# A change to a kernel

A Trainium2 kernel in raw Bass. Each change is traced through the code before it is run; then its result is given, and at the end why.

## The inputs

From the reference program:

~~~python
kernel_name = 'mk_decoder_postln_d1_seqx_r8_6158b8'
~~~

The reference program's inputs, by name, type and shape:

~~~text
x: float32 [32, 64, 128]
ctx_1024: float32 [32, 64, 128]
L0_attn_in_proj_w: float32 [384, 128]
L0_attn_in_proj_b: float32 [384]
L0_attn_out_proj_w: float32 [128, 128]
L0_attn_out_proj_b: float32 [128]
L0_xattn_Wq: float32 [128, 128]
L0_xattn_bq: float32 [128]
L0_xattn_Wk: float32 [128, 128]
L0_xattn_bk: float32 [128]
L0_xattn_Wv: float32 [128, 128]
L0_xattn_bv: float32 [128]
L0_xattn_Wo: float32 [128, 128]
L0_xattn_bo: float32 [128]
L0_ffn_sW1: float32 [1, 128, 512]
L0_ffn_sb1: float32 [1, 512]
L0_ffn_sW2: float32 [1, 512, 128]
L0_ffn_sb2: float32 [1, 128]
L0_ffn_rW1: float32 [15, 128, 256]
L0_ffn_rb1: float32 [15, 256]
L0_ffn_rW2: float32 [15, 256, 128]
L0_ffn_rb2: float32 [15, 128]
L0_ffn_gW: float32 [128, 15]
L0_ffn_gb: float32 [15]
~~~

## The kernel

This version passes the check below. Parts that the changes do not touch are left out, as marked.

~~~python
from contextlib import ExitStack
import concourse.bass as bass
from concourse import mybir
F32 = mybir.dt.float32
I32 = mybir.dt.int32
BF16 = mybir.dt.bfloat16
ALU = mybir.AluOpType
ACT = mybir.ActivationFunctionType
AX_X = mybir.AxisListType.X
P = 128
E = 128
S, B = 32, 64
T = S * B
NG = T // P
NC = 4
D = 8
# ... lines 17 to 23 stand in the diff
C_HG = 128
C_H4 = 132
C_N2 = 136
# ... lines 27 to 31 left out
NE = 15
FE = 256
NX = NE + 2
TOPK = 3
EW = FE + 2 * E + 2
ROOM = T + P
NT = TOPK * T // P + NE
NT += -NT % 4
NB = 8
XW = E + 2
ROWS = NE * ROOM + P
# ... lines 43 to 45 left out
def build(nc, x_t, x_n, ctx_t, w_pack, c_pack, b_col, b_row, e_w, e_b2, g_w, g_b, k_row, dst_rows, out):
# ... lines 47 to 52 left out
    x_srt = nc.dram_tensor("x_srt", [ROWS, XW], F32).ap()
    y_tok = nc.dram_tensor("y_tok", [NT * P + TOPK * T, E], F32).ap()
    with ExitStack() as ctx:
        def sb(name, shape, dt=F32):
            return ctx.enter_context(nc.sbuf_tensor(name, shape, dt))
        def sem(name):
            return ctx.enter_context(nc.semaphore(name))
        psum = ctx.enter_context(nc.psum_tensor("psum", [P, 8 * 512], F32))
        bank = [psum[:, 512 * i:512 * i + 512] for i in range(8)]
# ... lines 62 to 88 left out
        kv = sb("kv", [P, 2, NP, E])
        vx = sb("vx", [P, NP, 8, 2, 16])
# ... lines 91 to 93 left out
        res2 = sb("res2", [P, 2, 4, E])
# ... lines 95 to 99 left out
        gw = sb("gw", [P, NE])
        gb = sb("gb", [P, NE])
        kr = sb("kr", [P, K_END])
        dst = sb("dst", [P, NG * TOPK + NT], I32)
        tri = sb("tri", [P, P], BF16)
        ones = sb("ones", [P, P], BF16)
# ... lines 106 to 109 left out
        carry = sb("carry", [P, NC + 1, NE], BF16)
        rank = sb("rank", [P, 4, NE])
        sel = sb("sel", [P, 4 * TOPK, NE])
        idx = sb("idx", [P, NT], I32)
        slot = sb("slot", [P, NG * TOPK], mybir.dt.uint32)
        cnt = sb("cnt", [P, NE])
# ... lines 116 to 125 left out
        oh = sb("oh", [P, 4, TOPK, NE])
        gates = sb("gates", [P, NG, NE + 1])
# ... lines 128 to 133 left out
        k4_room = k4[:, :, :, :].rearrange("p a b c -> p (a b c)")
        vm_room = vm[:, :, :].rearrange("p b e -> p (b e)")
        orT = qm_room[:, 0:1024].rearrange("p (a b) -> p a b", a=2)
        x1T = xn[:, :, :].rearrange("p (c g) e -> p c (g e)", c=NC)
        km = qm_room[:, 1024:2048].rearrange("p (a h b) -> p a h b", a=2, h=4)
# ... lines 139 to 144 stand in the diff
        x2 = pay[:, :, 0, 0:E]
        qn = res2
        acc = xT[:, :].rearrange("p (g e) -> p g e", e=E)
# ... lines 148 to 152 left out
        x2T = ctxT
        gT = kv_room[0:NE + 1, 3072:4096].rearrange("p (a b) -> p a b", a=2)
        xn_room = xn[:, :, :].rearrange("p g e -> p (g e)")
        hb = xn_room[:, 0:2048].rearrange("p (a b c) -> p a b c", a=2, b=2)
        big = k4_room[0:1, 3072:3072 + NT * NE]
        stage = kv_room[:, 0:5 * EW].rearrange("p (a b) -> p a b", a=5)
        xin = k4_room[:, 0:NB * XW].rearrange("p (a b) -> p a b", a=NB)
        o = NB * XW
        xinT = k4_room[:, o:o + 2 * P].rearrange("p (a b) -> p a b", a=2)
        o += 2 * P
        hl = k4_room[:, o:o + 4 * P].rearrange("p (a f b) -> p a f b", a=2, f=2)
        o += 4 * P
        yl = k4_room[:, o:o + NB * E].rearrange("p (a b) -> p a b", a=NB)
        ident = cst[:, C_ID:C_ID + P]
        m_n2 = cst[:, C_N2:C_N2 + 2]
        m_h2 = cst[:, C_H2:C_H2 + 2]
        m_hg = cst[:, C_HG:C_HG + 4]
        m_h4 = cst[:, C_H4:C_H4 + 4]
# ... lines 171 to 179 left out
        s_vn = sem("s_vn")
# ... lines 181 to 204 left out
        s_x2T = sem("s_x2T")
        s_lg = sem("s_lg")
        s_lgs = sem("s_lgs")
# ... lines 208 to 211 left out
        s_slot = sem("s_slot")
        s_pay = sem("s_pay")
        s_scat = sem("s_scat")
        s_cnt = sem("s_cnt")
# ... lines 216 to 232 left out
        s_gT = sem("s_gT")
        s_acc = sem("s_acc")
# ... lines 235 to 250 left out
        s_cqp = sem("s_cqp")
        s_cq = sem("s_cq")
        s_cqst = [sem(f"s_cqst{c}") for c in range(NC)]
# ... lines 254 to 259 stand in the diff
        s_ex2 = sem("s_ex2")
        s_recip2 = sem("s_recip2")
        s_pn2 = sem("s_pn2")
# ... lines 263 to 265 left out
        s_on = sem("s_on")
# ... lines 267 to 269 left out
        s_orT = sem("s_orT")
        s_y2 = sem("s_y2")
        s_xb2 = sem("s_xb2")
        s_ln2 = sem("s_ln2")
# ... lines 274 to 285 left out
        def _(sp):
# ... lines 287 to 292 left out
            for c in range(NC):
                sp.wait_ge(s_vn, c + 1)
# ... lines 295 to 341 left out
            for i in range(NP + 1):
                if i < NP:
                    sp.wait_ge(s_on, i + 1)
# ... lines 345 to 348 left out
                if i >= 1:
# ... lines 350 to 352 left out
                    sp.dma_start(orow[:, (i - 1) % 8, :], by_row(o_scr)[:, i - 1, :]).then_inc(s_orl[(i - 1) // 4], 16)
            sp.wait_ge(s_rtc, 6)
            sp.dma_start(x_srt[NE * ROOM:ROWS, :], pad[:, :]).then_inc(s_fill, 16)
            sp.wait_ge(s_ends, 1)
            for e in range(0, NE, 4):
# ... lines 358 to 360 left out
                for j in range(k):
                    sp.dma_start(x_srt[bass.ds(ends_of[j], P), :], pad[:, :]).then_inc(s_fill, 16)
            sp.wait_ge(s_fill, 16 * (NE + 1))
            sp.wait_ge(s_scat, 16 * NG * TOPK)
            sp.wait_ge(s_tab, 1)
            for t in range(NT):
# ... lines 367 to 372 left out
                sp.dma_start(xin[:, t % NB, :], x_srt[bass.ds(row_of[t % 4], P), :]).then_inc(s_xin[t % NB], 16)
# ... lines 374 to 386 left out
        def _(pe):
            pe.wait_ge(s_const, 48)
            def proj_v(c):
                pe.wait_ge(s_xT[c], 16)
                if c >= 2:
                    pe.wait_ge(s_vn, c - 1)
                for j in range(4):
                    g = 4 * c + j
                    mm = pe.matmul(bank[6 + c % 2][:, E * j:E * j + E], xT[:, P * g:P * g + P], w[:, W_V:W_V + E],
                                   start=True, stop=True)
                mm.then_inc(s_vproj, 1)
# ... lines 398 to 411 left out
            def scores(g):
# ... lines 413 to 417 left out
                for b in range(4):
                    o = 128 * j + 32 * b
                    mm = pe.matmul(bank[2 + g % 2][:, 128 * b:128 * b + 128], qm[:, c % 2, 4 * j + b, :],
                                   k4[:, c % 2, :, o:o + 32], start=(b == 0), stop=False, skip_group_check=True)
                mm.then_inc(s_sc, 1)
            def subtract_max(g):
                pe.wait_ge(s_mb, g + 1)
                pe.matmul(bank[2 + g % 2][:, :], neg_id[:, :], mb[:, g % 2, :].unsqueeze(2).broadcast_to([P, 16, 32]),
                          start=False, stop=True, skip_group_check=True).then_inc(s_sub, 1)
            def weighted(g):
# ... lines 428 to 431 left out
                for b in range(4):
                    mm = pe.matmul(bank[4 + g % 2][:, 128 * b:128 * b + 128], vm[:, 4 * g + b, :],
                                   pt[:, g % 2, 128 * b:128 * b + 128], start=True, stop=True)
                mm.then_inc(s_u, 1)
# ... lines 436 to 441 stand in the diff
                for h in range(4):
                    mm = pe.matmul(bank[6 + c % 2][:, E * j:E * j + E], u[:, h, :], wom[:, h, :],
                                   start=(h == 0), stop=(h == 3))
                mm.then_inc(s_y, 1)
            def proj_ctx(c):
# ... lines 447 to 449 left out
                for j in range(4):
                    g = 4 * i + j
                    mm = pe.matmul(bank[0][:, E * j:E * j + E], ctxT[:, P * g:P * g + P],
                                   w[:, (X_K, X_V)[h]:(X_K, X_V)[h] + E], start=True, stop=True)
                mm.then_inc(s_ckp, 1)
            def x1_turned(c):
                pe.wait_ge(s_x1, 4 * c + 4)
                for j in range(4):
                    mm = pe.transpose(bank[6 + c % 2][:, P * j:P * j + P], res[:, c % 2, j, :], ident)
                mm.then_inc(s_x1t, 1)
            def proj_cq(c):
                pe.wait_ge(s_x1T, c + 1)
                for j in range(4):
                    mm = pe.matmul(bank[6 + c % 2][:, E * j:E * j + E], x1T[:, c, P * j:P * j + P],
                                   w[:, X_Q:X_Q + E], start=True, stop=True)
                mm.then_inc(s_cqp, 1)
            pe.wait_ge(s_xT[0], 16)
            proj_q(0)
# ... lines 468 to 474 stand in the diff
                    scores(0)
                if i < NG:
                    subtract_max(i)
# ... lines 478 to 487 left out
                if i in CTX_STEPS:
                    proj_ctx(CTX_STEPS.index(i))
# ... lines 490 to 494 left out
                    proj_cq(i // 4 - 2)
            def kq_turned(p):
                pe.wait_ge(s_kvl[p // 4], 256)
                pe.wait_ge(s_cql[p // 2], 64)
                if p >= 1:
                    pe.wait_ge(s_km, p)
                pe.transpose(bank[4][:, 0:P], kv[:, 0, p, :], ident)
# ... lines 502 to 507 stand in the diff
                    for n in range(2):
                        o = 256 * (h % 2)
                        mm = pe.matmul(bank[2 * (p % 2) + h // 2][64 * n:64 * n + 64, o:o + 256],
                                       km[:, p % 2, h, 64 * n:64 * n + 64], q4[:, p % 2, :, 64 * n:64 * n + 64],
                                       start=(h % 2 == 0), stop=False, skip_group_check=True)
                mm.then_inc(s_sc2, 1)
            def subtract_max2(p):
                pe.wait_ge(s_m2, p + 1)
                for k in range(2):
                    mm = pe.matmul(bank[2 * (p % 2) + k], neg_id[:, :], m2[:, p % 2, :].unsqueeze(1).broadcast_to([P, 8, B]),
                                   start=False, stop=True, skip_group_check=True)
                mm.then_inc(s_sub2, 1)
            def weighted2(p):
# ... lines 521 to 523 left out
                    pe.wait_ge(s_ot, p)
                for j in range(8):
                    mm = pe.matmul(bank[6][32 * (j % 4):32 * (j % 4) + 32, 128 * (j // 4):128 * (j // 4) + 128],
# ... lines 527 to 537 stand in the diff
                pe.wait_ge(s_ot, p + 1)
                if p >= 1:
                    pe.wait_ge(s_on, p)
                for j in range(2):
                    for h in range(2):
                        o = P * j + B * h
                        mm = pe.matmul(bank[7][0:64, P * j:P * j + P], ut[:, p % 2, o:o + B], id_h2[:, h, :],
                                       start=(h == 0), stop=(h == 1))
# ... lines 546 to 593 stand in the diff
                if k >= 2:
                    pe.wait_ge(s_ge, 2 * (k - 1))
                for a in range(2):
                    pe.matmul(bank[2 * (k % 2) + a], ew[:, NE + h, P * a:P * a + P], x2T[:, 512 * c:512 * c + 512],
                              start=True, stop=True).then_inc(s_h, 1)
            def shared_out(c, j):
# ... lines 600 to 608 stand in the diff
                                  ew[:, NE + k % 2, FE + E * a:FE + E * a + E], start=(k % 2 == 0 and a == 0), stop=False)
                mm = pe.matmul(o, gT[:, c % 2, P * j:P * j + P], b2[:, :], start=False, stop=True)
                if j == 3:
                    mm.then_inc(s_ye, 1)
# ... lines 613 to 621 left out
            for i in range(STEPS2):
                if 3 <= i < NP + 3:
                    weighted2(i - 3)
                if i < NP:
                    subtract_max2(i)
                if i + 2 < NP:
                    kq_turned(i + 2)
                if i + 1 < NP:
                    scores2(i + 1)
                if i >= 4:
                    o_by_token(i - 4)
# ... lines 633 to 672 stand in the diff
                shared_in(k)
            for j in range(4):
                shared_out(NC - 1, j)
            def tile_turned(t):
# ... lines 677 to 679 left out
                pe.transpose(bank[t % 2][:, 0:P], xin[:, t % NB, 0:E], ident).then_inc(s_xit, 1)
            def tile_in(t):
# ... lines 682 to 685 left out
                for a in range(2):
                    mm = pe.matmul(bank[2 + t % 2][:, P * a:P * a + P], stage[:, t % 5, P * a:P * a + P],
                                   xinT[:, t % 2, :], start=True, stop=True)
                mm.then_inc(s_hl, 1)
            def tile_out(t):
# ... lines 691 to 693 left out
                for a in range(2):
                    mm = pe.matmul(bank[6 + t % 2][:, 0:E], hl[:, t % 2, a, :],
                                   stage[:, t % 5, FE + E * a:FE + E * a + E], start=(a == 0), stop=(a == 1))
                mm.then_inc(s_yo, 1)
# ... lines 698 to 706 left out
        def _(act):
# ... lines 708 to 710 left out
            act.dma_start(gw[:, :], g_w).then_inc(s_small, 16)
# ... lines 712 to 715 left out
            def q_masked(c):
# ... lines 717 to 719 left out
                for h in range(4):
                    a = act.activation(qm[:, c % 2, :, 32 * h:32 * h + 32],
                                       bank[0][:, :].rearrange("p (b s) -> p b s", s=S), ACT.Identity,
                                       bias=bqm[:, h:h + 1], scale=m_hg[:, h:h + 1])
                a.then_inc(s_qm, 1)
            def k_masked(c):
# ... lines 726 to 728 left out
                for h in range(4):
                    a = act.activation(k4[:, c % 2, h, :], bank[1][:, :], ACT.Identity, bias=bkm[:, h:h + 1],
                                       scale=m_h4[:, h:h + 1])
                a.then_inc(s_k4, 1)
            def exps(g):
# ... lines 734 to 736 left out
                act.activation(ex[:, g % 3, :], bank[2 + g % 2][:, :], ACT.Exp, scale=SCALE1).then_inc(s_ex, 1)
# ... lines 738 to 744 left out
            act.mul(neg_id[:, :], ident, -1.0).then_inc(s_prep, 1)
# ... lines 746 to 748 left out
            for c in range(2):
                act.wait_ge(s_vproj, 2 * c + 1)
                act.copy(vn[:, 8 * c:8 * c + 4, :].rearrange("p g e -> p (g e)"), bank[6][:, :]).then_inc(s_vn, 1)
                act.wait_ge(s_vproj, 2 * c + 2)
                act.copy(vn[:, 8 * c + 4:8 * c + 8, :].rearrange("p g e -> p (g e)"), bank[7][:, :]).then_inc(s_vn, 1)
            def x1T_out(c):
                act.wait_ge(s_x1t, c + 1)
                act.copy(x1T[:, c, :], bank[6 + c % 2]).then_inc(s_x1T, 1)
# ... lines 757 to 766 left out
                    x1T_out(i // 4 - 2)
            def k_masked2(p):
                act.wait_ge(s_kqt, p + 1)
                if p >= 2:
# ... lines 771 to 779 stand in the diff
                    act.wait_ge(s_pv2, p - 2)
                act.activation(e2[:, p % 3, :], psum[:, 1024 * (p % 2):1024 * (p % 2) + 1024], ACT.Exp,
                               scale=SCALE2).then_inc(s_ex2, 1)
            def u2_out(p):
# ... lines 784 to 786 left out
                act.copy(ut[:, p % 2, :], bank[6][:, 0:256]).then_inc(s_ot, 1)
            def on_out(p):
                act.wait_ge(s_ont, p + 1)
                if p >= 2:
                    act.wait_ge(s_ost[p % 2], 32 * (p // 2))
                act.copy(on[0:64, p % 2, :].rearrange("t (n j c) -> t j n c", n=2, j=8),
# ... lines 793 to 799 stand in the diff
            def payload(c):
                act.wait_ge(s_x2, 4 * c + 4)
                for k in range(1, TOPK):
                    act.copy(pay[:, 4 * c:4 * c + 4, k, 0:E], x2[:, 4 * c:4 * c + 4, :]).then_inc(s_pay, 1)
            def orT_out(c):
# ... lines 805 to 811 stand in the diff
                    if k >= 2 and a == 0:
                        act.wait_ge(s_ye, k // 2)
                    act.activation(hb[:, k % 2, a, :], bank[2 * (k % 2) + a], ACT.Gelu,
                                   bias=ew[:, NE + k % 2, EW - 2 + a:EW - 1 + a]).then_inc(s_ge, 1)
            k_masked2(0)
            k_masked2(1)
            for i in range(STEPS2):
                if 3 <= i < NP + 3:
                    u2_out(i - 3)
                if i < NP:
                    exps2(i)
                if i + 2 < NP:
# ... lines 824 to 826 left out
                if i - 2 in TURN[:2]:
                    x2T_out(TURN.index(i - 2))
                    exp_logits(TURN.index(i - 2))
                if i - 3 in TURN[:2]:
                    payload(TURN.index(i - 3))
# ... lines 832 to 850 stand in the diff
                if i < NT:
                    t = i
# ... lines 853 to 859 left out
                if i >= 1:
# ... lines 861 to 864 left out
                    act.activation(yl[:, t % NB, :], bank[6 + t % 2][:, 0:E], ACT.Copy,
                                   scale=xin[:, t % NB, E:E + 1]).then_inc(s_yl, 1)
        @block.vector
        def _(dve):
            dve.memset(vm[:, 0:B // 2, :].rearrange("p b e -> p (b e)"), 0.0).then_inc(s_zero_d, 1)
            dve.wait_ge(s_const, 48)
            dve.tensor_scalar(bqm[:, :], m_hg, bcol[:, 0:1], None, ALU.mult)
            dve.tensor_scalar(bkm[:, :], m_h4, bcol[:, 1:2], None, ALU.mult).then_inc(s_prep, 1)
            for h in range(4):
                ins = dve.tensor_scalar(wom[:, h, :], w[:, W_O:W_O + E], m_h4[:, h:h + 1], None, ALU.mult)
            ins.then_inc(s_prep, 1)
            def ctx_out(c):
# ... lines 877 to 879 left out
                dve.tensor_tensor(kv[:, h, 4 * i:4 * i + 4, :],
                                  bank[0].rearrange("p (g e) -> p g e", e=E),
                                  brow[:, r:r + E].unsqueeze(1).broadcast_to([P, 4, E]), ALU.add).then_inc(s_ck, 1)
# ... lines 883 to 918 left out
            def ln1_apply(c):
                dve.wait_ge(s_rstd, 2 * (c + 1))
                for j in range(4):
                    dve.tensor_scalar(res[:, c % 2, j, :], res[:, c % 2, j, :], mv[:, c % 2, j, 0:1],
                                      rstd[:, c % 2, j:j + 1], ALU.subtract, ALU.mult).then_inc(s_x1, 1)
            def cq_out(c):
# ... lines 925 to 927 left out
                dve.tensor_tensor(qn[:, c % 2, :, :], bank[6 + c % 2].rearrange("p (g e) -> p g e", e=E),
                                  brow[:, R_XQ:R_XQ + E].unsqueeze(1).broadcast_to([P, 4, E]), ALU.add).then_inc(s_cq, 1)
            dve.wait_ge(s_brow, 16)
            for i in range(STEPS1):
# ... lines 932 to 939 left out
                if i in CTX_STEPS:
                    ctx_out(CTX_STEPS.index(i))
                if i >= 8 and i % 4 == 0 and i // 4 - 2 < NC:
                    ln1_stats(i // 4 - 2)
                if i >= 9 and i % 4 == 1 and i // 4 - 2 < NC:
# ... lines 945 to 950 stand in the diff
                    dve.wait_ge(s_sub2, p - 1)
                with nc.allow_low_precision(reason="any shift near the maximum serves the softmax"):
# ... lines 953 to 963 left out
            def ln2_stats(c):
                dve.wait_ge(s_y2, c + 1)
# ... lines 966 to 972 stand in the diff
                    ins = dve.bn_stats(bst2[:, c % 2, j, :], res2[:, c % 2, j, :])
                ins.then_inc(s_ln2, 1)
                dve.wait_ge(s_ln2, 3 * (c + 1) - 1)
                for j in range(4):
                    ins = dve.bn_aggr(mv2[:, c % 2, j, :], bst2[:, c % 2, j, :])
                ins.then_inc(s_ln2, 1)
            def ln2_apply(c):
                dve.wait_ge(s_rstd2, 2 * (c + 1))
                for j in range(4):
                    dve.tensor_scalar(x2[:, 4 * c + j, :], res2[:, c % 2, j, :], mv2[:, c % 2, j, 0:1],
                                      rstd2[:, c % 2, j:j + 1], ALU.subtract, ALU.mult).then_inc(s_x2, 1)
            step = [0]
            def routed(ins):
                step[0] += 1
                ins.then_inc(s_rt, 1)
                dve.wait_ge(s_rt, step[0])
# ... lines 989 to 995 stand in the diff
                dve.wait_ge(s_lgs, 3 * c + 2)
                dve.tensor_tensor(lc, lc, lmax[:, 4 * c:4 * c + 4].unsqueeze(2).broadcast_to([P, 4, NE]),
                                  ALU.subtract).then_inc(s_lgs, 1)
            def route_top(c):
                lc = lg[:, 0:4, :]
                lsc = lsum[:, 4 * c:4 * c + 4]
                dve.wait_ge(s_lge, c + 1)
                routed(dve.tensor_reduce(lsc, lc, AX_X, ALU.add))
                routed(dve.reciprocal(lsc, lsc))
                routed(dve.tensor_tensor(lc, lc, lsc.unsqueeze(2).broadcast_to([P, 4, NE]), ALU.mult))
                for g in range(4 * c, 4 * c + 4):
                    ins = dve.max(top[:, g % 4, :], lg[:, g % 4, :])
                routed(ins)
                for g in range(4 * c, 4 * c + 4):
                    ins = dve.max_index(topi[:, g % 4, :], top[:, g % 4, :], lg[:, g % 4, :])
                routed(ins)
                o4 = oh[:, :, :, :]
                routed(dve.tensor_tensor(o4, kr[:, K_IOTA:K_IOTA + NE].unsqueeze(1).unsqueeze(1).broadcast_to([P, 4, TOPK, NE]),
                                         topi[:, :, 0:TOPK].unsqueeze(3).broadcast_to([P, 4, TOPK, NE]), ALU.is_equal))
                with nc.allow_low_precision(reason="zeros and ones"):
                    routed(dve.tensor_reduce(msk[:, 4 * c:4 * c + 4, :], o4.rearrange("p g k e -> p g e k"), AX_X, ALU.add))
                with nc.allow_low_precision(reason="small whole numbers"):
                    routed(dve.tensor_reduce(mskf[:, :], msk[:, 4 * c:4 * c + 4, :].rearrange("p g e -> p e g"), AX_X, ALU.add))
                    dve.tensor_tensor(carry[:, c + 1, :], carry[:, c, :], mskf[:, :], ALU.add).then_inc(s_msk, 1)
            def route_slots(c):
                o4 = oh[:, 0:4, :, :]
# ... lines 1022 to 1028 stand in the diff
                                         rank[:, :, :].unsqueeze(2).broadcast_to([P, 4, TOPK, NE]), ALU.mult))
                dve.tensor_copy(pay[:, 4 * c:4 * c + 4, :, E], top[:, 0:4, 0:TOPK]).then_inc(s_slot, 1)
                with nc.allow_low_precision(reason="whole numbers below 2**24"):
                    dve.tensor_reduce(slot[:, 12 * c:12 * c + 12], sel[:, :, :], AX_X, ALU.add).then_inc(s_slot, 1)
                routed(dve.tensor_tensor(o4, o4, top[:, :, 0:TOPK].unsqueeze(3).broadcast_to([P, 4, TOPK, NE]), ALU.mult))
                dve.tensor_reduce(gates[:, 4 * c:4 * c + 4, 0:NE], o4.rearrange("p g k e -> p g e k"),
                                  AX_X, ALU.add).then_inc(s_gates, 1)
            for h in range(2):
                ins = dve.tensor_scalar(id_h2[:, h, :], ident, m_h2[:, h:h + 1], None, ALU.mult)
            ins.then_inc(s_rtc, 1)
            dve.tensor_copy(tri[:, :], cst[:, C_TRI:C_TRI + P]).then_inc(s_rtc, 1)
            dve.memset(ones[:, :], 1.0).then_inc(s_rtc, 1)
            dve.memset(gates[:, :, NE:NE + 1], 1.0)
            dve.memset(carry[:, 0, :], 0.0).then_inc(s_rtc, 1)
# ... lines 1043 to 1045 left out
            dve.tensor_copy(pay[:, :, :, E + 1].bitcast(I32),
                            dst[:, 0:NG * TOPK].rearrange("p (g k) -> p g k", k=TOPK)).then_inc(s_rtc, 1)
            dve.wait_ge(s_rtc, 6)
            def gates_out(c):
# ... lines 1050 to 1093 stand in the diff
            gates_out(3)
            NJ = T // P
            routed(dve.tensor_tensor(big[:, 0:NE * NJ].rearrange("p (e j) -> p e j", j=NJ),
                                     cnt[0:1, :].unsqueeze(2).broadcast_to([1, NE, NJ]),
                                     kr[0:1, K_J:K_J + NJ].unsqueeze(1).broadcast_to([1, NE, NJ]), ALU.is_gt))
            routed(dve.tensor_reduce(nt[0:1, :], big[:, 0:NE * NJ].rearrange("p (e j) -> p e j", j=NJ), AX_X, ALU.add))
            routed(dve.tensor_tensor(big[:, 0:NE * NE].rearrange("p (e j) -> p e j", j=NE),
                                     nt[0:1, :].unsqueeze(1).broadcast_to([1, NE, NE]),
                                     kr[0:1, K_L:K_END].rearrange("p (e j) -> p e j", j=NE), ALU.mult))
            routed(dve.tensor_reduce(cnt[0:1, :], big[:, 0:NE * NE].rearrange("p (e j) -> p e j", j=NE), AX_X, ALU.add))
            big_te = big[:, 0:NT * NE].rearrange("p (t e) -> p t e", e=NE)
            routed(dve.tensor_tensor(big_te, cnt[0:1, :].unsqueeze(1).broadcast_to([1, NT, NE]),
                                     kr[0:1, K_T:K_T + NT].unsqueeze(2).broadcast_to([1, NT, NE]), ALU.is_le))
            routed(dve.tensor_reduce(te[0:1, :], big_te, AX_X, ALU.add))
            routed(dve.tensor_tensor(big_te, big_te, nt[0:1, :].unsqueeze(1).broadcast_to([1, NT, NE]), ALU.mult))
            routed(dve.tensor_reduce(tprev[0:1, :], big_te, AX_X, ALU.add))
            routed(dve.scalar_tensor_tensor(out=tprev[0:1, :], in0=tprev[0:1, :], scalar=-float(P),
                                            in1=kr[0:1, K_TP:K_TP + NT], op0=ALU.mult, op1=ALU.add))
            routed(dve.scalar_tensor_tensor(out=tprev[0:1, :], in0=te[0:1, :], scalar=float(ROOM),
                                            in1=tprev[0:1, :], op0=ALU.mult, op1=ALU.add))
            routed(dve.tensor_scalar(tprev[0:1, :], tprev[0:1, :], float(NE * ROOM), None, ALU.min))
            routed(dve.tensor_copy(t_row[:, :], tprev[0:1, :]))
            dve.tensor_copy(t_expert[:, :], te[0:1, :]).then_inc(s_tab, 1)
            shared_result(3)
            dve.wait_ge(s_tab, 1)
            for i in range(-2, NT):
                if i >= 0 and i % 4 == 0:
                    for t in range(i, i + 4):
                        dve.wait_ge(s_xin[t % NB], 16 * (t // NB + 1))
                    dve.tensor_tensor(idx[:, i:i + 4], xin[:, i % NB:i % NB + 4, E + 1].bitcast(I32),
                                      dst[:, NG * TOPK + i:NG * TOPK + i + 4], ALU.max).then_inc(s_idx, 1)
# ... lines 1125 to 1130 left out
                if i + 2 < NT:
# ... lines 1132 to 1137 left out
                    dve.tensor_copy(stage[:, t % 5, :],
                                    ew[:, bass.ds(expert_of[t % 4], 1), :].rearrange("p a b -> p (a b)")).then_inc(s_stage, 1)
            for c in range(NC + 1):
                if c < NC:
                    a = acc[:, 4 * c:4 * c + 4, :]
                    dve.wait_ge(s_ytl[c], 16 * TOPK)
                    for k in range(TOPK):
                        dve.tensor_tensor(a, a, routed_y[k][:, 4 * c:4 * c + 4, :], ALU.add).then_inc(s_sum3, 1)
                        dve.wait_ge(s_sum3, TOPK * c + k + 1)
# ... lines 1147 to 1153 left out
                if c >= 1:
                    dve.wait_ge(s_rstd3, 2 * c)
                    for j in range(4):
                        g = 4 * (c - 1) + j
                        ins = dve.tensor_scalar(acc[:, g, :], acc[:, g, :], mv3[:, g, 0:1], rstd3[:, g:g + 1],
                                                ALU.subtract, ALU.mult)
                    ins.then_inc(s_fin, 1)
        @block.gpsimd
        def _(pool):
# ... lines 1163 to 1166 left out
            pool.tensor_tensor(xn[:, :, :], xn[:, :, :],
                               brow[:, R_BO:R_BO + E].unsqueeze(1).broadcast_to([P, NG, E]), ALU.add).then_inc(s_xb, 1)
            def normalise(g):
                pool.wait_ge(s_recip, 2 * (g + 1))
                pool.tensor_tensor(ex[:, g % 3, :].rearrange("p (a t) -> p a t", t=S),
                                   ex[:, g % 3, :].rearrange("p (a t) -> p a t", t=S),
                                   rs[:, g % 2, :].unsqueeze(2).broadcast_to([P, 16, S]), ALU.mult).then_inc(s_pn, 1)
# ... lines 1174 to 1178 left out
            def v_apart(p):
                pool.wait_ge(s_kvl[p // 4], 256)
                pool.tensor_tensor(vx[:, p, :, :, :],
                                   kv[:, 1, p, :].rearrange("p (j c) -> p j c", j=8).unsqueeze(2).broadcast_to([P, 8, 2, 16]),
                                   m_n2.unsqueeze(1).unsqueeze(3).broadcast_to([P, 8, 2, 16]), ALU.mult).then_inc(s_vx, 1)
# ... lines 1184 to 1187 left out
            def normalise2(p):
                pool.wait_ge(s_recip2, 2 * (p + 1))
                pool.tensor_tensor(e2[:, p % 3, :].rearrange("p (h t) -> p h t", t=B),
                                   e2[:, p % 3, :].rearrange("p (h t) -> p h t", t=B),
                                   r2[:, p % 2, :].unsqueeze(1).broadcast_to([P, 16, B]), ALU.mult).then_inc(s_pn2, 1)
            def x1_biased(c):
                pool.wait_ge(s_x1l[c], 16)
                pool.tensor_tensor(x1[:, 4 * c:4 * c + 4, :], x1[:, 4 * c:4 * c + 4, :],
                                   brow[:, R_XO:R_XO + E].unsqueeze(1).broadcast_to([P, 4, E]), ALU.add).then_inc(s_xb2, 1)
            def rsqrt2(c):
                pool.wait_ge(s_ln2, 3 * (c + 1))
                pool.tensor_scalar(rstd2[:, c % 2, :], mv2[:, c % 2, :, 1], EPS, None, ALU.add).then_inc(s_rstd2, 1)
                pool.wait_ge(s_rstd2, 2 * (c + 1) - 1)
                pool.tensor_tensor(rstd2[:, c % 2, :], rstd2[:, c % 2, :], half[:, :], ALU.pow).then_inc(s_rstd2, 1)
# ... lines 1202 to 1209 left out
                    x1_out(i - 10)
            rsqrt1(NC - 1)
            for g in range(NG - 6, NG):
# ... lines 1213 to 1226 stand in the diff
                if i <= NP:
# ... lines 1228 to 1238 stand in the diff
                pool.indirect_dma_start(out=y_tok, out_offset=bass.IndirectOffsetOnAxis(
                    ap=idx[:, t:t + 1].bitcast(mybir.dt.uint32), axis=0),
                    in_=yl[:, t % NB, :], in_offset=None).then_inc(s_ysc[t % NB], 16)
# ... lines 1242 to 1246 left out
def layout(inputs):
# ... lines 1248 to 1257 left out
    a["w_pack"] = np.concatenate([w_in, f("L0_attn_out_proj_w").T, f("L0_xattn_Wq"), f("L0_xattn_Wk"),
                                  f("L0_xattn_Wv"), f("L0_xattn_Wo")], axis=1)
    a["c_pack"] = np.concatenate(
# ... lines 1261 to 1263 left out
        axis=1).astype(np.float32)
    bi = f("L0_attn_in_proj_b")
    a["b_col"] = np.stack([bi[0:E], bi[E:2 * E], bi[2 * E:3 * E], bi[0:E]], axis=1)
# ... lines 1267 to 1272 left out
    a["e_w"] = np.concatenate([w1, w2, b1], axis=2)
# ... lines 1274 to 1279 left out
    rows = NT * P + np.arange(TOPK)[None, None, :] * T + P * np.arange(NG)[None, :, None] + p[:, None, None]
    a["dst_rows"] = np.concatenate([rows.reshape(P, NG * TOPK), P * t[None, :] + p[:, None]], axis=1).astype(np.int32)
# ... lines 1282 to 1294 left out
~~~

## The check

Each version is built for the chip and then run in the instruction-level simulator with its race detector on. The run must end, and the outputs must be finite and agree with the reference within bounds. A version can fail by a data race, a semaphore race, a deadlock, NaN or inf, wrong values, a read of memory that it has not written, or a refusal by the build. The simulator fills memory that was never written with NaN and refuses most reads of bytes that still belong to an earlier tile.

## Change 1, to the kernel above

~~~diff
--- before.py
+++ after.py
@@ -17,7 +17,7 @@
 NP = NG
 STEPS1 = NG + 8
 STEPS2 = NP + 3
-TURN = (11, 15, 17)
+TURN = (10, 14)
 EPS = 1e-5
 W_Q, W_K, W_V, W_O, X_Q, X_K, X_V, X_O = (i * E for i in range(8))
 C_ID = 0
@@ -139,6 +139,7 @@
         q4 = qm_room[:, 2048:3072].rearrange("p (a h b) -> p a h b", a=2, h=4)
         ut = qm_room[:, 3072:3584].rearrange("p (a b) -> p a b", a=2)
         on = qm_room[:, 3584:4096].rearrange("p (a b) -> p a b", a=2)
+        qt = k4_room[:, 3072:3328].rearrange("p (a b) -> p a b", a=2)
         e2 = k4_room[:, 0:3072].rearrange("p (a b) -> p a b", a=3)
         orow = vm_room[:, NG * TOPK * XW:NG * TOPK * XW + 8 * E].rearrange("p (g e) -> p g e", e=E)
         pay = vm_room[:, 0:NG * TOPK * XW].rearrange("p (g k e) -> p g k e", g=NG, k=TOPK)
@@ -254,6 +255,7 @@
         s_cql = [sem(f"s_cql{p}") for p in range(NP // 2)]
         s_kqt = sem("s_kqt")
         s_km = sem("s_km")
+        s_q4 = sem("s_q4")
         s_sc2 = sem("s_sc2")
         s_m2 = sem("s_m2")
         s_sub2 = sem("s_sub2")
@@ -436,6 +438,8 @@
             def out_proj(g):
                 c, j = g // 4, g % 4
                 pe.wait_ge(s_us, g + 1)
+                if g == 0:
+                    pe.wait_ge(s_vn, NC)
                 if j == 0 and c >= 2:
                     pe.wait_ge(s_cq, c - 1)
                 u = us[:, g % 2, :].rearrange("p (h t) -> p h t", h=4)
@@ -468,7 +472,6 @@
             proj_k(0)
             for c in range(NC):
                 proj_v(c)
-            pe.wait_ge(s_vn, NC)
             pe.wait_ge(s_prep, 3)
             for i in range(STEPS1):
                 if i == 0:
@@ -502,6 +505,7 @@
                 pe.transpose(bank[4][:, P:2 * P], qs[:, p, :], ident).then_inc(s_kqt, 1)
             def scores2(p):
                 pe.wait_ge(s_km, p + 1)
+                pe.wait_ge(s_q4, p + 1)
                 if p >= 2:
                     pe.wait_ge(s_ex2, p - 1)
                 for h in range(4):
@@ -527,11 +531,13 @@
                                    vx[:, p, j, :, :].rearrange("p a b -> p (a b)"), e2[:, p % 3, 128 * j:128 * j + 128],
                                    start=True, stop=True)
                 mm.then_inc(s_pv2, 1)
-            bank5_reader = [None]
-            def bank5_free():
-                if bank5_reader[0]:
-                    pe.wait_ge(*bank5_reader[0])
-                    bank5_reader[0] = None
+            chain_reader = {}
+            def chain_bank(c, reader):
+                b = 7 if c == NC - 1 else 5
+                if b in chain_reader:
+                    pe.wait_ge(*chain_reader[b])
+                chain_reader[b] = reader
+                return bank[b]
             def o_by_token(p):
                 if p == 0:
                     pe.wait_ge(s_rtc, 6)
@@ -546,48 +552,44 @@
                 mm.then_inc(s_ont, 1)
             def orow_turned(c):
                 pe.wait_ge(s_orl[c], 64)
-                bank5_free()
-                for j in range(4):
-                    mm = pe.transpose(bank[5][:, P * j:P * j + P], orow[:, (4 * c + j) % 8, :], ident)
+                bk = chain_bank(c, (s_orT, c + 1))
+                for j in range(4):
+                    mm = pe.transpose(bk[:, P * j:P * j + P], orow[:, (4 * c + j) % 8, :], ident)
                 mm.then_inc(s_ort, 1)
             def out_proj2(c):
-                pe.wait_ge(s_orT, c + 1)
-                for j in range(4):
-                    mm = pe.matmul(bank[5][:, E * j:E * j + E], orT[:, c % 2, P * j:P * j + P], w[:, X_O:X_O + E],
+                bk = chain_bank(c, (s_ln2, 3 * c + 1))
+                for j in range(4):
+                    mm = pe.matmul(bk[:, E * j:E * j + E], orT[:, c % 2, P * j:P * j + P], w[:, X_O:X_O + E],
                                    start=True, stop=True)
                 mm.then_inc(s_y2, 1)
-                bank5_reader[0] = (s_ln2, 3 * c + 1)
             def x2_turned(c):
                 pe.wait_ge(s_x2, 4 * c + 4)
-                bank5_free()
-                for j in range(4):
-                    mm = pe.transpose(bank[5][:, P * j:P * j + P], x2[:, 4 * c + j, :], ident)
+                bk = chain_bank(c, (s_x2T, c + 1))
+                for j in range(4):
+                    mm = pe.transpose(bk[:, P * j:P * j + P], x2[:, 4 * c + j, :], ident)
                 mm.then_inc(s_x2t, 1)
-                bank5_reader[0] = (s_x2T, c + 1)
             def logits(c):
-                bank5_free()
+                bk = chain_bank(c, (s_lgs, 3 * c + 1))
                 for j in range(4):
                     g = 4 * c + j
-                    mm = pe.matmul(bank[5][:, 16 * j:16 * j + NE], x2T[:, P * g:P * g + P], gw[:, :], start=True, stop=True)
+                    mm = pe.matmul(bk[:, 16 * j:16 * j + NE], x2T[:, P * g:P * g + P], gw[:, :], start=True, stop=True)
                 mm.then_inc(s_lg, 1)
-                bank5_reader[0] = (s_lgs, 3 * c + 1)
             def ranks(c):
                 pe.wait_ge(s_msk, c + 1)
-                bank5_free()
-                for j in range(4):
-                    o = bank[5][:, 16 * j:16 * j + NE]
+                bk = chain_bank(c, (s_slot, 3 * c + 1))
+                for j in range(4):
+                    o = bk[:, 16 * j:16 * j + NE]
                     pe.matmul(o, tri[:, :], msk[:, 4 * c + j, :], start=True, stop=False)
                     for i in range(j):
                         pe.matmul(o, ones[:, :], msk[:, 4 * c + i, :], start=False, stop=False)
                     mm = pe.matmul(o, ones[:, :], carry[:, c, :], start=False, stop=True)
                 mm.then_inc(s_pre, 1)
-                bank5_reader[0] = (s_slot, 3 * c + 1)
             def gates_turned(c):
                 pe.wait_ge(s_gates, c + 1)
-                if c >= 1:
-                    pe.wait_ge(s_gT, c)
-                for j in range(4):
-                    mm = pe.transpose(bank[6][0:NE + 1, P * j:P * j + P], gates[:, 4 * c + j, :], ident)
+                if c >= 2:
+                    pe.wait_ge(s_acc, c - 1)
+                for j in range(4):
+                    mm = pe.transpose(bank[4 + 2 * (c % 2)][0:NE + 1, P * j:P * j + P], gates[:, 4 * c + j, :], ident)
                 mm.then_inc(s_gt, 1)
             def shared_in(k):
                 c, h = k // 2, k % 2
@@ -600,9 +602,7 @@
                 if j == 0:
                     pe.wait_ge(s_ge, 4 * c + 4)
                     pe.wait_ge(s_gT, c + 1)
-                    if c >= 2:
-                        pe.wait_ge(s_acc, c - 1)
-                o = bank[(4, 7)[c % 2]][:, E * j:E * j + E]
+                o = bank[4 + 2 * (c % 2)][:, E * j:E * j + E]
                 for k in range(2 * c, 2 * c + 2):
                     for a in range(2):
                         pe.matmul(o, hb[:, k % 2, a, P * j:P * j + P],
@@ -633,40 +633,45 @@
                 if i - 2 in TURN[:2]:
                     x2_turned(TURN.index(i - 2))
                     logits(TURN.index(i - 2))
-                if i - 3 in TURN[:2]:
-                    ranks(TURN.index(i - 3))
+                if i - 3 == TURN[0]:
+                    ranks(0)
                 if i in TURN:
                     orow_turned(TURN.index(i))
                     out_proj2(TURN.index(i))
+            def shared_outs(c, js):
+                for j in js:
+                    shared_out(c, j)
             o_by_token(NP - 1)
-            x2_turned(2)
+            ranks(1)
+            orow_turned(2)
             pe.wait_ge(s_ex2, NP)
+            pe.wait_ge(s_km, NP)
             pe.wait_ge(s_ot, NP)
             gates_turned(0)
             pe.wait_ge(s_ffw, 16)
             shared_in(0)
-            logits(2)
+            out_proj2(2)
             shared_in(1)
-            for j in range(4):
-                shared_out(0, j)
-            ranks(2)
+            shared_outs(0, range(4))
+            x2_turned(2)
+            pe.wait_ge(s_on, NP)
             orow_turned(3)
             shared_in(2)
+            logits(2)
             out_proj2(3)
             gates_turned(1)
             shared_in(3)
-            pe.wait_ge(s_on, NP)
-            for j in range(4):
-                shared_out(1, j)
+            shared_outs(1, range(2))
+            ranks(2)
             x2_turned(3)
+            shared_outs(1, range(2, 4))
+            logits(3)
             gates_turned(2)
             shared_in(4)
-            logits(3)
             shared_in(5)
-            for j in range(3):
-                shared_out(2, j)
+            shared_outs(2, range(3))
             ranks(3)
-            pe.matmul(bank[5][:, 64:64 + NE], ones[:, :], carry[:, NC, :], start=True, stop=True).then_inc(s_cnt, 1)
+            pe.matmul(bank[7][:, 64:64 + NE], ones[:, :], carry[:, NC, :], start=True, stop=True).then_inc(s_cnt, 1)
             shared_out(2, 3)
             gates_turned(NC - 1)
             for k in (6, 7):
@@ -771,9 +776,9 @@
                     act.wait_ge(s_sc2, p - 1)
                 for h in range(4):
                     act.activation(km[:, p % 2, h, :], bank[4][:, 0:P], ACT.Copy, scale=m_hg[:, h:h + 1])
-                for h in range(4):
-                    a = act.activation(q4[:, p % 2, h, :], bank[4][:, P:2 * P], ACT.Copy, scale=m_h4[:, h:h + 1])
-                a.then_inc(s_km, 1)
+                if p >= 2:
+                    act.wait_ge(s_q4, p - 1)
+                act.copy(qt[:, p % 2, :], bank[4][:, P:2 * P]).then_inc(s_km, 1)
             def exps2(p):
                 act.wait_ge(s_sub2, p + 1)
                 if p >= 3:
@@ -793,7 +798,7 @@
                          bank[7][0:64, 0:256].rearrange("t (j n c) -> t j n c", n=2, j=8)).then_inc(s_on, 1)
             def x2T_out(c):
                 act.wait_ge(s_x2t, c + 1)
-                act.copy(x2T[:, 512 * c:512 * c + 512], bank[5]).then_inc(s_x2T, 1)
+                act.copy(x2T[:, 512 * c:512 * c + 512], bank[7 if c == NC - 1 else 5]).then_inc(s_x2T, 1)
             def exp_logits(c):
                 act.wait_ge(s_lgs, 3 * c + 3)
                 act.activation(lg[:, :, :], lg[:, :, :], ACT.Exp).then_inc(s_lge, 1)
@@ -805,7 +810,7 @@
                 act.wait_ge(s_ort, c + 1)
                 if c >= 2:
                     act.wait_ge(s_y2, c - 1)
-                act.copy(orT[:, c % 2, :], bank[5]).then_inc(s_orT, 1)
+                act.copy(orT[:, c % 2, :], bank[7 if c == NC - 1 else 5]).then_inc(s_orT, 1)
             def shared_gelu(k):
                 for a in range(2):
                     act.wait_ge(s_h, 2 * k + a + 1)
@@ -832,19 +837,20 @@
                 if i in TURN:
                     orT_out(TURN.index(i))
             on_out(NP - 1)
+            orT_out(2)
+            shared_gelu(0)
+            shared_gelu(1)
             x2T_out(2)
-            shared_gelu(0)
-            exp_logits(2)
-            shared_gelu(1)
-            payload(2)
             orT_out(3)
             shared_gelu(2)
+            exp_logits(2)
+            payload(2)
             shared_gelu(3)
             x2T_out(3)
+            exp_logits(3)
+            payload(3)
             shared_gelu(4)
-            exp_logits(3)
             shared_gelu(5)
-            payload(3)
             shared_gelu(6)
             shared_gelu(7)
             for i in range(NT + 1):
@@ -945,6 +951,12 @@
                     ln1_apply(i // 4 - 2)
                 if i >= 11 and i % 4 == 3:
                     cq_out(i // 4 - 2)
+            def q_masked2(p):
+                dve.wait_ge(s_km, p + 1)
+                if p >= 2:
+                    dve.wait_ge(s_sc2, p - 1)
+                dve.tensor_tensor(q4[:, p % 2, :, :], qt[:, p % 2, :].unsqueeze(1).broadcast_to([P, 4, P]),
+                                  m_h4.unsqueeze(2).broadcast_to([P, 4, P]), ALU.mult).then_inc(s_q4, 1)
             def head_max(p):
                 dve.wait_ge(s_sc2, p + 1)
                 if p >= 2:
@@ -966,7 +978,7 @@
                 dve.wait_ge(s_xb2, c + 1)
                 if c >= 2:
                     dve.wait_ge(s_x2, 4 * (c - 1))
-                dve.tensor_tensor(res2[:, c % 2, :, :].rearrange("p g e -> p (g e)"), bank[5],
+                dve.tensor_tensor(res2[:, c % 2, :, :].rearrange("p g e -> p (g e)"), bank[7 if c == NC - 1 else 5],
                                   x1[:, 4 * c:4 * c + 4, :].rearrange("p g e -> p (g e)"), ALU.add).then_inc(s_ln2, 1)
                 dve.wait_ge(s_ln2, 3 * (c + 1) - 2)
                 for j in range(4):
@@ -989,7 +1001,7 @@
             def route_logits(c):
                 lc = lg[:, 0:4, :]
                 dve.wait_ge(s_lg, c + 1)
-                dve.tensor_tensor(lc, bank[5][:, 0:64].rearrange("p (g e) -> p g e", e=16)[:, :, 0:NE],
+                dve.tensor_tensor(lc, bank[7 if c == NC - 1 else 5][:, 0:64].rearrange("p (g e) -> p g e", e=16)[:, :, 0:NE],
                                   gb[:, :].unsqueeze(1).broadcast_to([P, 4, NE]), ALU.add).then_inc(s_lgs, 1)
                 dve.wait_ge(s_lgs, 3 * c + 1)
                 dve.tensor_reduce(lmax[:, 4 * c:4 * c + 4], lc, AX_X, ALU.max).then_inc(s_lgs, 1)
@@ -1022,7 +1034,7 @@
                 dve.wait_ge(s_pre, c + 1)
                 if c == NC - 1:
                     dve.wait_ge(s_cnt, 1)
-                dve.tensor_tensor(rank[:, :, :], bank[5][:, 0:64].rearrange("p (g e) -> p g e", e=16)[:, :, 0:NE],
+                dve.tensor_tensor(rank[:, :, :], bank[7 if c == NC - 1 else 5][:, 0:64].rearrange("p (g e) -> p g e", e=16)[:, :, 0:NE],
                                   kr[:, K_BASE:K_BASE + NE].unsqueeze(1).broadcast_to([P, 4, NE]), ALU.add).then_inc(s_slot, 1)
                 dve.wait_ge(s_slot, 3 * c + 1)
                 routed(dve.tensor_tensor(sel[:, :, :].rearrange("p (g k) e -> p g k e", k=TOPK), o4,
@@ -1050,44 +1062,52 @@
                 dve.wait_ge(s_gt, c + 1)
                 if c >= 2:
                     dve.wait_ge(s_ye, c - 1)
-                dve.tensor_copy(gT[:, c % 2, :], bank[6][0:NE + 1, :]).then_inc(s_gT, 1)
+                dve.tensor_copy(gT[:, c % 2, :], bank[4 + 2 * (c % 2)][0:NE + 1, :]).then_inc(s_gT, 1)
             def shared_result(c):
                 dve.wait_ge(s_ye, c + 1)
                 dve.scalar_tensor_tensor(out=acc[:, 4 * c:4 * c + 4, :],
                                          in0=x2[:, 4 * c:4 * c + 4, :], scalar=2.0,
-                                         in1=bank[(4, 7)[c % 2]].rearrange("p (g e) -> p g e", e=E),
+                                         in1=bank[4 + 2 * (c % 2)].rearrange("p (g e) -> p g e", e=E),
                                          op0=ALU.mult, op1=ALU.add).then_inc(s_acc, 1)
             for i in range(STEPS2):
                 if i == 0:
+                    q_masked2(0)
+                    q_masked2(1)
                     head_max(0)
                 if 1 <= i < NP + 1:
                     head_sum(i - 1)
                 if i + 1 < NP:
                     head_max(i + 1)
+                if i + 2 < NP:
+                    q_masked2(i + 2)
                 if i - 1 in TURN:
                     ln2_apply(TURN.index(i - 1))
                 if i - 2 in TURN[:2]:
                     route_logits(TURN.index(i - 2))
-                if i - 3 in TURN[:2]:
-                    route_top(TURN.index(i - 3))
-                    route_slots(TURN.index(i - 3))
+                if i - 3 == TURN[0]:
+                    route_top(0)
+                    route_slots(0)
                 if i in TURN:
                     ln2_stats(TURN.index(i))
+            route_top(1)
+            route_slots(1)
             gates_out(0)
+            ln2_stats(2)
+            ln2_apply(2)
+            shared_result(0)
             route_logits(2)
+            ln2_stats(3)
             route_top(2)
+            ln2_apply(3)
+            gates_out(1)
             route_slots(2)
-            shared_result(0)
-            ln2_stats(3)
-            gates_out(1)
-            ln2_apply(3)
+            route_logits(3)
+            route_top(3)
             shared_result(1)
             gates_out(2)
-            route_logits(3)
-            route_top(3)
             route_slots(3)
             dve.wait_ge(s_cnt, 1)
-            routed(dve.tensor_copy(cnt[:, :], bank[5][:, 64:64 + NE]))
+            routed(dve.tensor_copy(cnt[:, :], bank[7][:, 64:64 + NE]))
             routed(dve.tensor_tensor(rank[:, 0, :], cnt[:, :], kr[:, K_BASE:K_BASE + NE], ALU.add))
             dve.tensor_copy(ends[:, :], rank[:, 0, :]).then_inc(s_ends, 1)
             shared_result(2)
@@ -1213,14 +1233,14 @@
                 x1_out(g)
             for p in range(NG - 2, NP):
                 v_apart(p)
-            def scatter(c):
-                pool.wait_ge(s_slot, 3 * c + 3)
-                pool.wait_ge(s_pay, 2 * c + 2)
-                for g in range(4 * c, 4 * c + 4):
-                    for k in range(TOPK):
-                        pool.indirect_dma_start(out=x_srt, out_offset=bass.IndirectOffsetOnAxis(
-                            ap=slot[:, TOPK * g + k:TOPK * g + k + 1], axis=0),
-                            in_=pay[:, g, k, :], in_offset=None).then_inc(s_scat, 16)
+            def scatter(first, count):
+                for n in range(first, first + count):
+                    g, k = n // TOPK, n % TOPK
+                    if n % 12 == 0 or n == first:
+                        pool.wait_ge(s_slot, 3 * (g // 4) + 3)
+                        pool.wait_ge(s_pay, 2 * (g // 4) + 2)
+                    pool.indirect_dma_start(out=x_srt, out_offset=bass.IndirectOffsetOnAxis(
+                        ap=slot[:, n:n + 1], axis=0), in_=pay[:, g, k, :], in_offset=None).then_inc(s_scat, 16)
             for c in range(NC):
                 x1_biased(c)
             for i in range(1, STEPS2):
@@ -1228,11 +1248,14 @@
                     normalise2(i - 1)
                 if i in TURN:
                     rsqrt2(TURN.index(i))
-            scatter(0)
-            scatter(1)
+                if i >= TURN[0] + 4:
+                    scatter(2 * (i - TURN[0] - 4), 2)
+            done = 2 * (STEPS2 - TURN[0] - 4)
+            scatter(done, 16 - done)
+            rsqrt2(2)
+            scatter(16, 8)
             rsqrt2(3)
-            scatter(2)
-            scatter(3)
+            scatter(24, 24)
             for t in range(NT):
                 pool.wait_ge(s_yl, t + 1)
                 pool.wait_ge(s_idx, t // 4 + 1)
~~~

### Trace

1. The diff in order.
- TURN becomes (10, 14).
- `qt` is a new view, `k4_room[:, 3072:3328]`. `s_q4` is a new semaphore.
- `s_vn >= NC` moves into `out_proj(0)`.
- `scores2` also waits for `s_q4`.
- `bank5_free` becomes `chain_bank`: bank 5 for c < 3, bank 7 for c = 3.
- `gates_turned`, `gates_out`, `shared_out` and `shared_result` use banks 4 and 6.
- The PE, ACT and DVE tails are reordered.
- ACT copies q to `qt`, and DVE builds `q4`.
- ACT and DVE readers of the chain use bank 7 for c = 3. The count matmul uses bank 7.
- Pool scatters by pieces and places `rsqrt2(2)` after the loop.

2. Moved `s_vn` wait. `proj_v` writes banks 6 and 7, which ACT reads. Can a PE write now overtake the last copies? In the loop scores use banks 2/3, weighted 4/5 and context 0. The first writer of 6 or 7 is `out_proj(0)`, which now waits for `s_vn >= 4`. Bank 7 is first written by chunk 1, later on the same queue. The move holds.

3. `qt` memory. k4_room has 2*4*512 = 4096 columns, and `qt` is 3072..3327.
- `e2` ends at 3072. `yl` ends at 1040+256+512+1024 = 2832.
- `big` starts at 3072, but `q_masked2(15)`, the last reader of `qt`, had waited for `s_km` 16, and DVE writes `big` after `head_max(15)`, whose `s_sc2 >= 16` PE raises only after its wait for `s_q4 >= 16`.
- Phase-1 `k4` is read by PE `scores`. The first `qt` write follows `s_kqt >= 1`, raised by a later PE transpose, and matmuls complete in order.

No overlap is left open.

4. `q4` and `qt` handshakes. For p = 0, ACT copies and raises `s_km` to 1, DVE writes `q4[0]` and raises `s_q4` to 1, and `scores2(0)` waits for both.
- For p = 2, ACT waits for `s_q4 >= 1` before `qt[0]`, and DVE waits for `s_sc2 >= 1` before `q4[0]`.
- For p = 15, the waits are `s_q4 >= 14` and `s_sc2 >= 14`, which mean p = 13 is done.
- `km` keeps its own `s_sc2` wait.
- The operands are [P,4,P] against broadcasts of `qt` and `m_h4`, all SBUF on VectorE, legal.

5. Does this ring deadlock? At PE step i, `kq_turned(i+2)` needs `s_km >= i+2`, from ACT step i-1. `scores2(i+1)` needs `q_masked2(i+1)`, from DVE step i-1. DVE step i does `head_max(i+1)` and then `q_masked2(i+2)`. That needs ACT's copy at step i, which needs `s_q4 >= i+1`, from DVE step i-2. At step 0, DVE takes q 0 and q 1 one by one. The PE prelude is left out, but each of these needs only its own `kq_turned`. No cycle.

6. Loop steps for the turns. At i = 10, `orow_turned(0)` needs rows 0..3, whose `o_by_token(3)` came at i = 7.
- i = 11: `ln2_apply(0)` after pool's `rsqrt2(0)` at 10.
- i = 12: transpose and logits.
- i = 13: `ranks(0)` and `route_slots(0)`.
- i = 14: `orow_turned(1)` waits for `(s_slot, 1)`.
- i = 15 and 16: apply and logits of chunk 1.
- i = 17: `payload(1)`.

SP's orow slot waits are left out. Rows 8..15 reuse slots freed by turns 0 and 1, both inside the loop.

7. Bank 5 after the loop. `ranks(1)` waits for `(s_lgs, 4)`, `orow_turned(2)` for `(s_slot, 4)`, `out_proj2(2)` for `(s_orT, 3)`. `x2_turned(2)` waits for `(s_ln2, 7)`, `logits(2)` for `(s_x2T, 3)`, `ranks(2)` for `(s_lgs, 7)`. Each is the increment of the instruction that read the bank.

8. Bank 7 for chunk 3. `chain_reader` has no entry for 7, so who guards against `on_out(15)`? `pe.wait_ge(s_on, NP)` stands directly before `orow_turned(3)`. Then come `(s_orT, 4)`, `(s_ln2, 10)`, `(s_x2T, 4)` and `(s_lgs, 10)`. DVE reads ranks of c = 3 only after `s_cnt >= 1`, so the count matmul with `start=True` does not collide with a read. It clears bits of finished groups only, which leaves data, as the Trainium skill on PSUM states.

9. Banks 4 and 6. `gates_turned(0)` writes bank 4 after `s_km >= 16`, which ends ACT's reads there. `gates_turned(1)` writes bank 6 after `s_ot >= 16`. `shared_out(0)` and `shared_out(1)` wait for `s_gT` 1 and 2. `gates_turned(2)` waits for `s_acc >= 1`, and `gates_turned(3)` for `s_acc >= 2`. `shared_result(0)` and `shared_result(1)` are the readers of the same banks.

10. Tile phase: `tile_out` uses banks 6 and 7, while `shared_result(3)` now reads 6 and the count copy read 7. Lines 682 to 685 and 691 to 693 are left out. The `stage` copies follow `shared_result(3)` on DVE, and `tile_in` has to wait for its stage. This closes on that consumer's wait, unprinted here.

11. Tail deadlock walk.
- DVE `route_top(1)` needs `s_lge` 2, given in ACT step 16. `ranks(1)` then feeds `route_slots(1)`.
- `ln2_stats(2)` needs `out_proj2(2)`, which needs ACT's `orT_out(2)`, first after `on_out(15)`.
- `ln2_apply(2)` needs pool's `rsqrt2(2)`, behind scatters needing `s_slot >= 6` and `s_pay >= 4`, both earlier.
- `shared_result(0)` needs `s_ge` 4 and `s_gT` 1, then `logits(2)` follows.
- `shared_out(1,0)` needs `s_ge` 8, so ACT passes `exp_logits(2)`, fed by `route_logits(2)`. It also needs `gates_out(1)`, behind `ln2_stats(3)`, `route_top(2)` and `ln2_apply(3)`. PE issued `out_proj2(3)` before it, and pool's `rsqrt2(3)` needs only slots 6.
- `ranks(2)` precedes DVE's `route_slots(2)`.
- `logits(3)` needs `x2T_out(3)`, which stands after `shared_gelu(3)` and is free.
- `shared_out(2,0)` needs `s_ge` 12 and `s_gT` 3. ACT passes `exp_logits(3)` from `route_logits(3)`, and gelus 4 and 5 need `s_ye` 2, given. DVE `gates_out(2)` follows `route_top(3)`.
- `ranks(3)` then frees `route_slots(3)`.
- `gates_turned(3)` needs `s_acc` 2, already given.

Every wait is met from earlier issue.

12. Single buffers. `lg`, `oh`, `top` and `rank` are rewritten by `route_logits(3)` and `route_top(3)` only after `route_slots(2)`. `route_logits(1)` at step 16 follows `route_slots(0)` at step 13. `hb[0]` in `shared_gelu(2)` waits for `s_ye` 1, and `gT[0]` in `gates_out(2)` for `s_ye` 1. `res2[0]` for c = 2 waits for `s_x2` 4.

13. Scatter indices. Loop steps 14..18 give n = 0..9, and done = 2*(19-14) = 10. Then come 10..15, 16..23 and 24..47, 48 in all, as `16 * NG * TOPK` expects. At n = 10 and n = 16 (both first) and n = 12, 24, 36 the waits are slot 3, 6, 6, 9, 12, so every piece waits for its own chunk.

14. Weighing: no race, cycle or changed value was found. The riskiest new access is bank 7 for chunk 3 beside `on_out`, closed by `pe.wait_ge(s_on, NP)`. What remains is the unprinted tile waits and rooms. The forecast is a pass.

Verdict before the run: it passes the check (chance of passing: 88 in 100).

### Result

The version passed the check.

## Why change 1 passed

A near version failed with a data race:

~~~text
PsumBankConflict: PSUM bank conflict (core 0): Activation READ(psum) and the earlier DVE READ(psum) both use PSUM bank 4, partitions 0-31, and nothing orders them: the earlier instruction is DVE instruction #144 and engine Activation is only synchronized with DVE instructions through #135.
Prior Instruction I-4902 : DVE TensorTensor wait:S[s_kqt]>=1 out=[dt.float32@qm_set+2048:[[4096, 128], [1, 512]]] in=[dt.float32@psum_set+2176:[[4096, 128], [0, 4], [1, 128]], dt.float32@cst_set+132:[[268, 128], [1, 4], [0, 128]]] op=AluOpType.mult  update:S[s_q4]++1
[cut]
~~~

From that version to this one:

~~~diff
--- before.py
+++ after.py
@@ -140,4 +140,5 @@
         ut = qm_room[:, 3072:3584].rearrange("p (a b) -> p a b", a=2)
         on = qm_room[:, 3584:4096].rearrange("p (a b) -> p a b", a=2)
+        qt = k4_room[:, 3072:3328].rearrange("p (a b) -> p a b", a=2)
         e2 = k4_room[:, 0:3072].rearrange("p (a b) -> p a b", a=3)
         orow = vm_room[:, NG * TOPK * XW:NG * TOPK * XW + 8 * E].rearrange("p (g e) -> p g e", e=E)
@@ -501,5 +502,4 @@
                 if p >= 1:
                     pe.wait_ge(s_km, p)
-                    pe.wait_ge(s_q4, p)
                 pe.transpose(bank[4][:, 0:P], kv[:, 0, p, :], ident)
                 pe.transpose(bank[4][:, P:2 * P], qs[:, p, :], ident).then_inc(s_kqt, 1)
@@ -647,5 +647,4 @@
             pe.wait_ge(s_ex2, NP)
             pe.wait_ge(s_km, NP)
-            pe.wait_ge(s_q4, NP)
             pe.wait_ge(s_ot, NP)
             gates_turned(0)
@@ -777,6 +776,8 @@
                     act.wait_ge(s_sc2, p - 1)
                 for h in range(4):
-                    a = act.activation(km[:, p % 2, h, :], bank[4][:, 0:P], ACT.Copy, scale=m_hg[:, h:h + 1])
-                a.then_inc(s_km, 1)
+                    act.activation(km[:, p % 2, h, :], bank[4][:, 0:P], ACT.Copy, scale=m_hg[:, h:h + 1])
+                if p >= 2:
+                    act.wait_ge(s_q4, p - 1)
+                act.copy(qt[:, p % 2, :], bank[4][:, P:2 * P]).then_inc(s_km, 1)
             def exps2(p):
                 act.wait_ge(s_sub2, p + 1)
@@ -952,8 +953,8 @@
                     cq_out(i // 4 - 2)
             def q_masked2(p):
-                dve.wait_ge(s_kqt, p + 1)
+                dve.wait_ge(s_km, p + 1)
                 if p >= 2:
                     dve.wait_ge(s_sc2, p - 1)
-                dve.tensor_tensor(q4[:, p % 2, :, :], bank[4][:, P:2 * P].unsqueeze(1).broadcast_to([P, 4, P]),
+                dve.tensor_tensor(q4[:, p % 2, :, :], qt[:, p % 2, :].unsqueeze(1).broadcast_to([P, 4, P]),
                                   m_h4.unsqueeze(2).broadcast_to([P, 4, P]), ALU.mult).then_inc(s_q4, 1)
             def head_max(p):
~~~

The easiest place to break is bank 4 in second attention. `kq_turned` puts turned k in columns 0 to P and turned q in P to 2P of the same bank. In this version Activation alone reads both: four `km` activations, then `act.copy(qt[:, p % 2, :], bank[4][:, P:2 * P]).then_inc(s_km, 1)`. DVE waits for `s_km` and builds `q4` from `qt` in SBUF, so it never touches bank 4 there. The queue is FIFO and the increment sits on the last reader, so `s_km` also frees the bank for PE; `s_q4` protects `qt` and `q4`.

In the near version `q_masked2` waited for `s_kqt`, not for `s_km`, and read `bank[4][:, P:2 * P]` while Activation read `bank[4][:, 0:P]`. The message names that pair: DVE I-4902 reading `psum_set+2176` (column 128 of bank 4), then an Activation read, with nothing ordering them. Different columns do not help. The deciding rule is in the message and in the Trainium skill's PSUM page: two engines may not read one bank and quadrant together, reads included. By that page the near version would raise `PSUM_COLLISION` and could return wrong data on a chip; not run.

The trace in hindsight. The forecast was right. Steps 4 and 9 carry it: DVE operands "all SBUF", and `s_km >= 16` "ends ACT's reads there". Neither asked whether DVE might read bank 4 during the loop, so the near fault's rule went unnamed. Two phrases are false. The first is in step 11: "pool's `rsqrt2(3)` needs only slots 6". The pool waits ahead of it include `s_slot` 6 and `s_pay` 4 and, in `rsqrt2(2)`, `s_ln2` 9, and `rsqrt2(3)` itself waits for `s_ln2` 12; all are met, so the conclusion stands. The second is in step 12: `rank` is not rewritten by `route_logits(3)` or `route_top(3)` but by `route_slots(3)`, which comes after `route_slots(2)`, whose read of `rank` is inside `routed` and so followed by DVE's wait on `s_rt`, so that conclusion stands too. The other numbers recount correctly, scatter totals and `yl` ending at 2832 included. Step 10 rested on left-out tile waits, step 6 on left-out orow waits, step 3 on an unprinted `k4` shape. The pass settles these for the checker; the chip was not run.

To carry over. When masking or copying work is split between ScalarE and VectorE, check whether both read one PSUM bank and quadrant without an ordering semaphore, even at disjoint columns; handing the second engine an SBUF copy removes the conflict if the copy's semaphore gates it.
